# A change to a kernel

A Trainium2 kernel in raw Bass. Each change is traced through the code before it is run; then its result is given, and at the end why.

## The inputs

From the reference program:

~~~python
kernel_name = 'mk_adaln_d1_jaxref_r4_3e8f2e'
~~~

The reference program's inputs, by name, type and shape:

~~~text
L0_attn_x: float32 [4, 512, 512]
L0_attn_Wxproj: float32 [257, 512]
L0_attn_Winproj: float32 [128, 512]
L0_attn_Woutproj: float32 [512, 128]
L0_attn_conv_w: float32 [512, 1, 4]
L0_attn_conv_b: float32 [512]
L0_attn_A_log: float32 [128]
L0_attn_D: float32 [512]
L0_ffn_w_router: float32 [2, 512]
L0_ffn_w_fc: float32 [2, 2048, 512]
L0_ffn_w_proj: float32 [2, 512, 2048]
L0_c: float32 [4, 512]
L0_wmod: float32 [512, 3072]
~~~

## The kernel

This version passes the check below. Parts that the changes do not touch are left out, as marked.

~~~python
import concourse.bass as bass
from concourse import mybir
import numpy as np
from contextlib import ExitStack
F32 = mybir.dt.float32
F32R = mybir.dt.float32r
I32 = mybir.dt.int32
U32 = mybir.dt.uint32
ALU = mybir.AluOpType
ACT = mybir.ActivationFunctionType
P = 128
NB = 4
L = 512
DM = 512
S = 128
TAPS = 4
PAD = TAPS - 1
HID = 2048
NE = 2
TOK = NB * L
KT = DM // P
TJ = L // P
TILE = 256
SUB = TILE // P
NT = TOK // TILE + 1
ROWS = NT * TILE
HB = 256
NHB = HID // HB
HM = HB // P
CH = 8
ROW = DM + 8
MODW = 3 * DM + 8
EPS = 1e-5
NO_TOKEN = 2 * TOK - 1
class Steps:
    def __init__(self, eng, sem):
        self.eng, self.sem, self.n = eng, sem, 0
    def mark(self, ins):
        ins.then_inc(self.sem, 1)
        self.n += 1
        return self.n
    def settle(self):
        self.eng.wait_ge(self.sem, self.n)
    def link(self, ins):
        self.mark(ins)
        self.settle()
def wait(eng, sem, count):
    if isinstance(count, int) and count <= 0:
        return
    eng.wait_ge(sem, count)
def build(nc, x, cT, wmod, wx, win, wout, conv_w, conv_b, A_log, Dvec, w_router, wffn, out):
    with ExitStack() as ctx:
        base = (nc.sbuf_base + 63) // 64 * 64
        def at(name, shape, dt, offset):
            return nc.alloc_sbuf_tensor_at(name, shape, dt, offset=base + offset)
        def sem(name):
            return ctx.enter_context(nc.semaphore(name))
        def psum(name):
            return ctx.enter_context(nc.psum_tensor(name, [P, 512], F32))
        CHB = CH * 512 * 4
        o_raw, o_whi = 0, CHB
        o_wlo = o_whi + CHB + 2 * TJ * ROW * 4
        o_xs = o_wlo + 2 * CHB
        XSB = KT * ROWS * 4
        o_acc = o_xs + 2 * XSB
        AB = HM * TILE * 4
# ... lines 67 to 73 left out
        acc = at("acc", [P, NT * SUB, DM], F32, o_acc)
# ... lines 75 to 77 left out
        relu_h = at("relu_h", [P, HM, TILE], F32, o_a + 2 * AB)
        twice_h = at("twice_h", [P, HM, TILE], F32, o_a + 3 * AB)
        a_full = at("a_full", [P, HM, TILE], F32, o_a + 4 * AB)
        res_row = [[at(f"res_row{o}_{s}", [P, ROW], F32, o_raw + (SUB * o + s) * ROW * 4) for s in range(SUB)] for o in range(2)]
        gb_row = [[at(f"gb_row{o}_{s}", [P, DM], F32, o_whi + (SUB * o + s) * DM * 4) for s in range(SUB)] for o in range(2)]
        res = at("res", [P, 2, TJ, ROW], F32, o_whi + CHB)
        z = at("z", [P, TJ, DM], F32, o_wlo + CHB)
        h2 = at("h2", [P, TJ, DM], F32, o_wlo + CHB + TJ * DM * 4)
        cur = [o_xs]
        def take(name, shape, dt=F32):
            o = cur[0]
            cur[0] += (int(np.prod(shape[1:])) * 4 + 31) // 32 * 32
            assert cur[0] <= o_const, cur[0] - o_const
            return at(name, shape, dt, o)
        o_bc = cur[0]
        bc = take("bc", [P, NB, MODW])
        x_in = take("x_in", [P, 2, TJ, DM])
# ... lines 95 to 101 left out
        hs = take("hs", [P, L])
        hT = take("hT", [P, KT, L + PAD])
        o_xc = cur[0]
        xc = take("xc", [P, 2, KT, L])
        diag = take("diag", [P, NB, KT, P])
        woutg = take("woutg", [P, NB, DM])
# ... lines 108 to 111 left out
        junk = take("junk", [P, DM])
# ... lines 113 to 119 left out
        packed = at("packed", [NB, MODW], F32, o_raw + 4 * DM * 4)
        cur = [o_const]
        top = 229368 - base
        def const(name, shape, dt=F32):
            o = cur[0]
            cur[0] += (int(np.prod(shape[1:])) * 4 + 31) // 32 * 32
            assert cur[0] <= top, cur[0] - top
            return at(name, shape, dt, o)
        ident = const("ident", [P, P])
        before = const("before", [P, P])
        ones = const("ones", [P, P])
        wdiff = const("wdiff", [P, DM])
# ... lines 132 to 150 left out
        st2 = const("st2", [P, TJ, 6])
        mv2 = const("mv2", [P, TJ, 2])
        ve2 = const("ve2", [P, TJ])
# ... lines 154 to 156 left out
        rs2 = const("rs2", [P, TJ])
        nm2 = const("nm2", [P, TJ])
# ... lines 159 to 176 left out
        pT = bank[0:2]
        pB, pC, pD, pX = bank[2:6]
        pR = bank[6:8]
# ... lines 180 to 182 left out
        ga_dram = nc.dram_tensor("ga_rows", [NB, DM], F32, kind="Internal").ap()
        gb_dram = nc.dram_tensor("gb_rows", [NB, DM], F32, kind="Internal").ap()
        mod_dram = nc.dram_tensor("mod_rows", [NB, MODW], F32, kind="Internal").ap()
        rows_dram = nc.dram_tensor("sorted_tokens", [ROWS, DM], F32, kind="Internal").ap()
        res_dram = nc.dram_tensor("sorted_residuals", [ROWS, ROW], F32, kind="Internal").ap()
# ... lines 188 to 195 left out
        s_x = [sem(f"x_landed{b}") for b in range(NB)]
        s_raw = [sem("raw_fc_landed"), sem("raw_proj_landed")]
        s_xs = [sem(f"sorted_landed{i}") for i in range(NT)]
        s_rr = [[sem(f"res_row_landed{o}_{i}") for i in range(SUB)] for o in range(2)]
        s_sc1 = sem("tokens_scattered")
        s_sc2 = sem("residuals_scattered")
        s_gr = [[sem(f"gb_row_landed{o}_{i}") for i in range(SUB)] for o in range(2)]
        s_out = [sem(f"out_scattered{i}") for i in range(SUB)]
        s_pass = sem("waits_passed")
        s_const = sem("pool_consts")
        s_dconst = sem("dve_consts")
# ... lines 207 to 211 left out
        s_mr = sem("mod_row_ready")
# ... lines 213 to 225 left out
        s_hT = sem("hT_ready")
# ... lines 227 to 240 left out
        s_x2 = sem("x2_ready")
        s_ve2 = sem("expert_stats_ready")
        s_l2 = sem("expert_ln_step")
        s_r2 = sem("expert_rstd_guess")
        s_rs2 = sem("expert_rstd_ready")
        s_z2 = sem("z2_ready")
# ... lines 247 to 260 left out
        s_dve = sem("dve_steps")
# ... lines 262 to 272 left out
        s_yy = [sem(f"y_done{s}") for s in range(SUB)]
# ... lines 274 to 276 left out
        s_or = [sem(f"out_row_ready{s}") for s in range(SUB)]
        EARLY = {1: (0, 1, 2), 2: (3, 4, 5), 3: (6, 7)}
        DVE_H2 = (2, 3)
        def h2_by_pool(b):
            return [j for j in range(TJ) if not (b == NB - 1 and j in DVE_H2)]
        block = ctx.enter_context(nc.Block())
        @block.sync
        def _(sp):
            def load_wmod(n, row):
                sp.dma_start(wm[n][:, :, :], wmod[row]).then_inc(s_wm[n], 16)
            def load_x(b):
                wait(sp, s_x2, TJ * (b - 1))
                sp.dma_start(x_in[:, b % 2], x[b]).then_inc(s_x[b], 16)
            sp.dma_start(c_sb[:, :], cT).then_inc(s_c, 16)
            load_wmod(0, 1)
            load_x(0)
            load_wmod(1, 0)
            for dst, src in ((cw[:, :, :], conv_w), (cb[:, :], conv_b), (Dv[:, :], Dvec), (Al[:, :], A_log)):
                sp.dma_start(dst, src).then_inc(s_small, 16)
            for dst, src in ((wx_sb[:, :, :], wx), (win_sb[:, :, :], win), (wout_sb[:, :], wout)):
                sp.dma_start(dst, src).then_inc(s_wt, 16)
            load_wmod(2, 2)
            sp.dma_start(wr[:, :, :].rearrange("p e d -> p (e d)"),
                         w_router.rearrange("e d -> (e d)").partition_broadcast(P)).then_inc(s_wr, 16)
            load_wmod(3, 4)
            load_x(1)
            load_wmod(4, 3)
            load_wmod(5, 5)
            sp.wait_ge(s_mr, 3)
            sp.dma_start(ga_dram, modrow[:, 2, :]).then_inc(s_md, 16)
            sp.wait_ge(s_md, 16)
            for b in range(NB):
                sp.dma_start(ga_bc[:, b, :], ga_dram[b].partition_broadcast(P)).then_inc(s_gbc, 16)
            load_x(2)
            sp.wait_ge(s_mr, 5)
            sp.dma_start(mod_dram, packed[:, :]).then_inc(s_md, 16)
            sp.wait_ge(s_md, 32)
            for b in range(NB):
                sp.dma_start(bc[:, b, :], mod_dram[b].partition_broadcast(P)).then_inc(s_bc[b], 16)
            sp.wait_ge(s_mr, 6)
            sp.dma_start(gb_dram, modrow[:, 3, :]).then_inc(s_md, 16)
            sp.wait_ge(s_md, 48)
            for i in range(2):
                sp.dma_start(raw[:, 4 * i:4 * i + 4], wffn[0][:, 4 * i:4 * i + 4]).then_inc(s_raw[i], 16)
            load_x(3)
            for i in range(2):
                sp.wait_ge(s_whi, 4 * i + 4)
                sp.wait_ge(s_wlo, 4 * i + 4)
                sp.dma_start(raw[:, 4 * i:4 * i + 4], wffn[1, :, 4 * i:4 * i + 4]).then_inc(s_raw[i], 16)
            sp.wait_ge(s_sc1, 16 * (NB * TJ + SUB))
            sp.wait_ge(s_x2, TJ * NB)
            for t in range(NT):
                sp.dma_start(sorted_rows[:, SUB * t:SUB * t + SUB],
                             rows_dram[TILE * t:TILE * t + TILE].rearrange("(s p) d -> p s d", p=P)).then_inc(s_xs[t], 16)
            with sp.Fori(2, NHB) as hb:
                for i in range(2):
                    sp.wait_ge(s_whi, CH * (hb - 1) + 4 * i + 4)
                    sp.wait_ge(s_wlo, CH * (hb - 1) + 4 * i + 4)
                    sp.dma_start(raw[:, 4 * i:4 * i + 4], wffn[hb, :, 4 * i:4 * i + 4]).then_inc(s_raw[i], 16)
            sp.wait_ge(s_whi, CH * NHB)
            sp.wait_ge(s_wlo, CH * NHB)
            sp.wait_ge(s_sc2, 16 * (NB * TJ + SUB))
            for t in range(NT):
                for s in range(SUB):
                    wait(sp, s_out[s], 16 * (t - 1))
                    sp.dma_start(res_row[t % 2][s][:, :], res_dram[TILE * t + P * s:TILE * t + P * s + P, :]).then_inc(s_rr[t % 2][s], 16)
        @block.gpsimd
        def _(pool):
            pool.memset(ident[:, :], 0.0).then_inc(s_const, 1)
# ... lines 346 to 359 left out
            for b in range(NB):
                pool.tensor_tensor(woutg[:, b, :], wout_sb[:, :], ga_bc[:, b, :], ALU.mult).then_inc(s_wg, 1)
            pool.wait_ge(s_mr, 6)
            pool.memset(res[:, :, :, DM:ROW], 0.0).then_inc(s_pad, 1)
            pool.wait_ge(s_pad, 1)
            def low(hb, c):
                pool.wait_ge(s_whi, CH * hb + c + 1)
                pool.tensor_tensor(Wlo[:, hb % 2, c, :], raw[:, c, :], Whi[:, hb % 2, c, :].bitcast(F32),
                                   ALU.subtract).then_inc(s_wlo, 1)
            for b in range(NB):
# ... lines 370 to 381 left out
                for j in range(TJ):
                    if b == NB - 1 and j in DVE_H2:
                        pool.wait_ge(s_h2d, DVE_H2.index(j) + 1)
                    pool.indirect_dma_start(out=rows_dram, out_offset=bass.IndirectOffsetOnAxis(ap=posI[:, j:j + 1], axis=0),
                                            in_=h2[:, j, :], in_offset=None).then_inc(s_sc1, 16)
                if b == NB - 1:
                    pool.wait_ge(s_n0, 2)
                    for g in range(SUB):
                        pool.indirect_dma_start(out=rows_dram, out_offset=bass.IndirectOffsetOnAxis(ap=gapI[:, g:g + 1], axis=0),
                                                in_=gap[:, 0:DM], in_offset=None).then_inc(s_sc1, 16)
                pool.wait_ge(s_tw, b + 1)
                pool.wait_ge(s_tid, b + 1)
                for j in range(TJ):
                    pool.indirect_dma_start(out=res_dram, out_offset=bass.IndirectOffsetOnAxis(ap=posI[:, j:j + 1], axis=0),
                                            in_=res[:, b % 2, j, :], in_offset=None).then_inc(s_sc2, 16)
            for g in range(SUB):
                pool.indirect_dma_start(out=res_dram, out_offset=bass.IndirectOffsetOnAxis(ap=gapI[:, g:g + 1], axis=0),
                                        in_=gap[:, :], in_offset=None).then_inc(s_sc2, 16)
            pool.wait_ge(s_sc1, 16 * (NB * TJ + SUB))
            with pool.Fori(1, NHB) as hb:
                with pool.Fori(0, CH) as c:
                    low(hb, c)
            def gather_gb(t):
                for s in range(SUB):
                    pool.wait_ge(s_rr[t % 2][s], 16 * (t // 2 + 1))
                    wait(pool, s_or[s], t - 1)
                    pool.indirect_dma_start(out=gb_row[t % 2][s][:, :], out_offset=None, in_=gb_dram,
                                            in_offset=bass.IndirectOffsetOnAxis(
                                                ap=res_row[t % 2][s][:, DM + 2:DM + 3].bitcast(I32), axis=0)).then_inc(s_gr[t % 2][s], 16)
            pool.wait_ge(s_yy[SUB - 1], NT * (NHB - 1))
            gather_gb(0)
            gather_gb(1)
            for t in range(NT):
                for s in range(SUB):
                    pool.wait_ge(s_or[s], t + 1)
                    pool.indirect_dma_start(out=out, out_offset=bass.IndirectOffsetOnAxis(
                                                ap=res_row[t % 2][s][:, DM + 1:DM + 2].bitcast(I32), axis=0),
                                            in_=acc[:, SUB * t + s, :], in_offset=None, bounds_check=TOK - 1,
                                            oob_is_err=False).then_inc(s_out[s], 16)
                if t + 2 < NT:
                    gather_gb(t + 2)
            for s in range(SUB):
                pool.wait_ge(s_out[s], 16 * NT)
        @block.scalar
        def _(act):
            def guess1(b):
                act.wait_ge(s_zz, b + 1)
                act.activation(lnv[:, :], ve[:, :], ACT.Ln).then_inc(s_l0, 1)
                act.wait_ge(s_l0, b + 1)
                act.activation(r0[:, :], lnv[:, :], ACT.Exp, scale=-0.5).then_inc(s_r0, 1)
            def normalize1(b):
                act.wait_ge(s_rs, b + 1)
                wait(act, s_zT, KT * b)
                for j in range(TJ):
                    act.activation(z[:, j, :], x_in[:, b % 2, j, :], ACT.Identity, bias=nm[:, j:j + 1],
                                   scale=rs[:, j:j + 1]).then_inc(s_z, 1)
            def modulate1(b):
                wait(act, s_cv, KT * b)
                wait(act, s_pb, 2 * b)
                for k in range(KT):
                    act.wait_ge(s_zT, KT * b + k + 1)
                    act.activation(hT[:, k, PAD:PAD + L], pT[k % 2][:, :], ACT.Identity,
                                   bias=cols[:, 0, k, b:b + 1], scale=cols[:, 1, k, b:b + 1]).then_inc(s_hT, 1)
                wait(act, s_y, TJ * (b - 1))
                for k in range(KT):
                    act.wait_ge(s_hT, KT * b + k + 1)
                    act.activation(xc[:, b % 2, k, :], hT[:, k, PAD:PAD + L], ACT.Identity,
                                   bias=cb[:, k:k + 1], scale=cw[:, k, PAD:TAPS]).then_inc(s_y0, 1)
            def exp_minus_abs(b):
                act.wait_ge(s_pd, b + 1)
                wait(act, s_dl, b)
                act.activation(u[:, :], pD[:, :], ACT.Abs).then_inc(s_ab, 1)
                act.wait_ge(s_ab, b + 1)
                act.activation(u[:, :], u[:, :], ACT.Exp, scale=-1.0).then_inc(s_u, 1)
            def log_part(b):
                act.wait_ge(s_w1, b + 1)
                act.activation(lw[:, :], w1[:, :], ACT.Ln).then_inc(s_lw, 1)
            def decay(b):
                act.wait_ge(s_dl, b + 1)
                wait(act, s_hm, b)
                act.activation(dA[:, :], delta[:, :], ACT.Exp, scale=Acol[:, 0:1]).then_inc(s_dA, 1)
            def guess2(b):
                act.wait_ge(s_ve2, b + 1)
                act.activation(lnv2[:, :], ve2[:, :], ACT.Ln).then_inc(s_l2, 1)
                act.wait_ge(s_l2, b + 1)
                act.activation(r02[:, :], lnv2[:, :], ACT.Exp, scale=-0.5).then_inc(s_r2, 1)
            def normalize2(b):
                act.wait_ge(s_rs2, b + 1)
                wait(act, s_sc1, 16 * TJ * b)
                for j in range(TJ):
                    act.activation(h2[:, j, :], res[:, b % 2, j, 0:DM], ACT.Identity, bias=nm2[:, j:j + 1],
                                   scale=rs2[:, j:j + 1]).then_inc(s_z2, 1)
            def margin_exp(b):
                act.wait_ge(s_al, b + 1)
                act.activation(eal[:, :], al[:, :], ACT.Exp, scale=-1.0).then_inc(s_ea, 1)
            def diagonals(b):
                for k in range(KT):
                    act.activation(diag[:, b, k, :], ident[:, :], ACT.Identity, scale=Dga[:, k, b:b + 1]).then_inc(s_diag, 1)
            def split(hb, c):
                act.activation(Whi[:, hb % 2, c, :], raw[:, c, :], ACT.Copy).then_inc(s_whi, 1)
# ... lines 482 to 500 left out
            for b in range(NB):
# ... lines 502 to 515 left out
                normalize2(b)
                if b + 2 < NB:
                    guess1(b + 2)
                if b == 0:
                    normalize1(b + 2)
                margin_exp(b)
                if 0 < b < NB - 2:
                    normalize1(b + 2)
            def high_rows(t):
                for s in range(SUB * t, SUB * t + SUB):
                    act.wait_ge(s_xt, s + 1)
                    act.activation(XShi[:, :, P * s:P * s + P], xP[s % 2][:, :].rearrange("p (k t) -> p k t", k=KT),
                                   ACT.Copy).then_inc(s_xhi, 1)
            def job(hb, t):
                i = NT * hb + t
                for m in range(HM):
                    act.wait_ge(s_h[m], i + 1)
                    wait(act, s_q[m], i)
                    act.activation(relu_h[:, m, :], hP[m][:, 0:TILE], ACT.Relu).then_inc(s_relu[m], 1)
                for m in range(HM):
                    act.wait_ge(s_q[m], i + 1)
                    wait(act, s_au[m], i)
                    act.activation(ahi[:, m, :], twice_h[:, m, :], ACT.Square, scale=0.5).then_inc(s_ah[m], 1)
                    wait(act, s_al2[m], i)
                    act.activation(a_full[:, m, :], twice_h[:, m, :], ACT.Square, scale=0.5).then_inc(s_af[m], 1)
# ... lines 541 to 561 left out
        def _(pe):
            def mod_row(r):
                wait(pe, s_mr, r - 1)
                if r >= 4:
                    pe.wait_ge(s_x2, TJ)
                pe.wait_ge(s_wm[r], 16)
                for k in range(KT):
                    mm = pe.matmul(pR[r % 2][0:NB, :], sc[:, NB * k:NB * k + NB], wm[r][:, k, :],
                                   start=(k == 0), stop=(k == KT - 1))
                mm.then_inc(s_mm, 1)
            def mod_columns(rows):
                for n in rows:
                    for k in range(KT):
                        o = NB * (KT * n + k)
                        mm = pe.transpose(pX[:, o:o + NB], modrow[0:NB, n, P * k:P * k + P], ident[0:NB, 0:NB])
                mm.then_inc(s_mc, 1)
            def transposes1(b):
                for k in range(KT):
                    wait(pe, s_hT, KT * b + k - 1)
                    for j in range(TJ):
                        if k == 0:
                            pe.wait_ge(s_z, TJ * b + j + 1)
                        mm = pe.transpose(pT[k % 2][:, P * j:P * j + P], z[:, j, P * k:P * k + P], ident[:, :])
                    mm.then_inc(s_zT, 1)
            def delta_product(b):
                wait(pe, s_dl, b)
                for k in range(KT):
                    pe.wait_ge(s_hT, KT * b + k + 1)
                    mm = pe.matmul(pD[:, :], wdb[:, k, :], hT[:, k, PAD:PAD + L], start=(k == 0), stop=(k == KT - 1))
                mm.then_inc(s_pd, 1)
            def B_C_products(b):
                wait(pe, s_hm, b)
                for n, bk in enumerate((pB, pC)):
                    for k in range(KT):
                        mm = pe.matmul(bk[:, :], wx_sb[:, k, S * n:S * n + S], hT[:, k, PAD:PAD + L],
                                       start=(k == 0), stop=(k == KT - 1))
                    mm.then_inc(s_pb, 1)
            def state_product(b):
                for k in range(KT):
                    pe.wait_ge(s_cv, KT * b + k + 1)
                    mm = pe.matmul(pX[:, :], win_sb[:, k, :], xc[:, b % 2, k, :], start=(k == 0), stop=(k == KT - 1))
                mm.then_inc(s_px, 1)
            def mixer_output(b):
                if b == 0:
                    pe.wait_ge(s_mr, 4)
                pe.wait_ge(s_hm, b + 1)
                pe.wait_ge(s_wg, b + 1)
                pe.wait_ge(s_diag, KT * (b + 1))
                for j in range(TJ):
                    if j < 2:
                        wait(pe, s_rk, b)
                    else:
                        pe.wait_ge(s_x2, TJ * b + j - 1)
                    tokens = slice(P * j, P * j + P)
                    pe.matmul(pR[j % 2][:, :], hs[:, tokens], woutg[:, b, :], start=True, stop=False)
                    for m in range(KT):
                        mm = pe.matmul(pR[j % 2][:, P * m:P * m + P], xc[:, b % 2, m, tokens], diag[:, b, m, :],
                                       start=False, stop=(m == KT - 1))
                    mm.then_inc(s_y, 1)
            def prefix(b):
                pe.wait_ge(s_m1, b + 1)
                pe.wait_ge(s_x2, TJ * (b + 1))
                pe.matmul(pR[0][:, 0:TJ], before[:, :], m1[:, :], start=True, stop=True).then_inc(s_pf, 1)
                pe.matmul(pR[1][:, 0:TJ], ones[:, :], m1[:, :], start=True, stop=True).then_inc(s_pf, 1)
            pe.wait_ge(s_silu, 1)
            mod_row(0)
            mod_row(1)
            pe.wait_ge(s_const, 8)
            pe.wait_ge(s_mr, 2)
            mod_columns((0, 1))
            transposes1(0)
# ... lines 633 to 635 left out
            B_C_products(0)
            pe.wait_ge(s_mr, 3)
            pe.wait_ge(s_cols, 1)
            mod_columns((2,))
            pe.wait_ge(s_cols, 2)
            state_product(0)
            mod_row(3)
            for b in range(NB):
                if b + 1 < NB:
                    transposes1(b + 1)
                mixer_output(b)
                if b + 1 < NB:
                    delta_product(b + 1)
                    if b == 0:
                        mod_row(4)
                        mod_row(5)
                    B_C_products(b + 1)
                    state_product(b + 1)
                prefix(b)
            def transpose_rows(t):
                for s in range(SUB * t, SUB * t + SUB):
                    pe.wait_ge(s_xs[t], 16)
                    wait(pe, s_xhi, s - 1)
                    wait(pe, s_xlo, s - 1)
                    for k in range(KT):
                        mm = pe.transpose(xP[s % 2][:, P * k:P * k + P], sorted_rows[:, s, P * k:P * k + P], ident[:, :])
                    mm.then_inc(s_xt, 1)
            PARTS = ((0, 0), (0, 1), (1, 0))
            W, XS, A = (Whi, Wlo), (XShi, XSlo), (ahi, alo)
            def fc(par, hb, t):
                i = NT * hb + t
                def body(e):
                    for m in range(HM):
                        n = 0
                        for k in range(KT):
                            for wp, xp in PARTS:
                                o = HB * (k % 2) + P * m
                                mm = pe.matmul(hP[m][:, 0:TILE], W[wp][:, par, 2 * e + k // 2, o:o + P],
                                               XS[xp][:, k, bass.ds(t * TILE, TILE)],
                                               start=(n == 0), stop=(n == 3 * KT - 1))
                                n += 1
                        mm.then_inc(s_h[m], 1)
# ... lines 678 to 685 left out
                def body(e):
                    for m in range(HM):
                        for s in range(SUB):
                            for n, (ap, wp) in enumerate(PARTS):
                                mm = pe.matmul(yP[s][:, :], A[ap][:, m, P * s:P * s + P], W[wp][:, par, 4 + 2 * e + m, :],
                                               start=(m == 0 and n == 0), stop=(m == HM - 1 and n == 2))
                            if m == HM - 1:
                                mm.then_inc(s_yy[s], 1)
                        if m < HM - 1:
                            mm.then_inc(s_au[m], 1)
# ... lines 696 to 703 left out
            def fc_weights_ready(hb):
                pe.wait_ge(s_whi, CH * hb + CH // 2)
                pe.wait_ge(s_wlo, CH * hb + CH // 2)
            def proj_weights_ready(hb):
                pe.wait_ge(s_whi, CH * (hb + 1))
                pe.wait_ge(s_wlo, CH * (hb + 1))
            def rest_of_block(par, hb, last=False):
                fc(par, hb, 1)
                proj_weights_ready(hb)
                proj(par, hb, 0)
                with pe.Fori(2, NT) as t:
                    fc(par, hb, t)
                    proj(par, hb, t - 1)
                if not last:
                    fc_weights_ready(hb + 1)
                    fc(1 - par, hb + 1, 0)
                proj(par, hb, NT - 1)
# ... lines 721 to 741 left out
        @block.vector
        def _(dve):
            own = Steps(dve, s_dve)
            def stats(rows, stt, mvt, vet, done):
                for j in range(TJ):
                    own.mark(dve.bn_stats(stt[:, j, :], rows(j)))
                own.settle()
                dve.sem_inc(s_pass, 1)
                for j in range(TJ):
                    own.mark(dve.bn_aggr(mvt[:, j, :], stt[:, j, :]))
                own.settle()
                dve.tensor_scalar(vet[:, :], mvt[:, :, 1], EPS, None, ALU.add).then_inc(done, 1)
            def newton(vet, guess, tmp, rst, mvt, nmt, ready):
                own.link(dve.tensor_tensor(tmp[:, :], guess[:, :], guess[:, :], ALU.mult))
                own.link(dve.tensor_tensor(tmp[:, :], tmp[:, :], vet[:, :], ALU.mult))
                own.link(dve.tensor_scalar(tmp[:, :], tmp[:, :], -0.5, 1.5, ALU.mult, ALU.add))
                own.link(dve.tensor_tensor(rst[:, :], guess[:, :], tmp[:, :], ALU.mult))
                dve.scalar_tensor_tensor(nmt[:, :], mvt[:, :, 0], -1.0, rst[:, :], ALU.mult, ALU.mult).then_inc(ready, 1)
            def stats1(b):
                dve.wait_ge(s_x[b], 16)
                wait(dve, s_rs, b)
                stats(lambda j: x_in[:, b % 2, j, :], st, mv, ve, s_zz)
            def newton1(b):
                dve.wait_ge(s_r0, b + 1)
                dve.wait_ge(s_zz, b + 1)
                wait(dve, s_z, TJ * b)
                newton(ve, r0, tt, rs, mv, nm, s_rs)
            def conv(b, tap, ks, done):
                for k in ks:
                    if tap == 0:
                        dve.wait_ge(s_y0, KT * b + k + 1)
                    else:
                        dve.wait_ge(s_dve, done[k])
                    ins = dve.scalar_tensor_tensor(xc[:, b % 2, k, :], hT[:, k, tap:tap + L],
                                                   cw[:, k, tap:tap + 1], xc[:, b % 2, k, :], ALU.mult, ALU.add)
                    if tap < PAD - 1:
                        done[k] = own.mark(ins)
                    else:
                        ins.then_inc(s_cv, 1)
            def softplus_residue(b):
                dve.wait_ge(s_u, b + 1)
                wait(dve, s_lw, b)
                dve.tensor_scalar(w1[:, :], u[:, :], 1.0, None, ALU.add).then_inc(s_w1, 1)
                dve.wait_ge(s_w1, b + 1)
                own.link(dve.scalar_tensor_tensor(u[:, :], w1[:, :], -1.0, u[:, :], ALU.add, ALU.subtract))
            def softplus(b):
                dve.wait_ge(s_lw, b + 1)
                own.link(dve.tensor_tensor(lw[:, :], lw[:, :], u[:, :], ALU.subtract))
                wait(dve, s_dA, b)
                dve.scalar_tensor_tensor(delta[:, :], pD[:, :], 0.0, lw[:, :], ALU.max, ALU.add).then_inc(s_dl, 1)
            def scan(b):
                dve.wait_ge(s_dl, b + 1)
                dve.wait_ge(s_pb, 2 * b + 1)
                own.link(dve.tensor_tensor(Bu[:, :], delta[:, :], pB[:, :], ALU.mult))
                dve.wait_ge(s_px, b + 1)
                dve.tensor_tensor(Bu[:, :], Bu[:, :], pX[:, :], ALU.mult).then_inc(s_bu, 1)
                dve.wait_ge(s_bu, b + 1)
                dve.wait_ge(s_dA, b + 1)
                wait(dve, s_y, TJ * b)
                own.link(dve.tensor_tensor_scan(hs[:, :], dA[:, :], Bu[:, :], 0.0, ALU.mult, ALU.add))
                dve.wait_ge(s_pb, 2 * b + 2)
                dve.tensor_tensor(hs[:, :], hs[:, :], pC[:, :], ALU.mult).then_inc(s_hm, 1)
            def residual(b, j):
                dve.wait_ge(s_y, TJ * b + j + 1)
                dve.tensor_tensor(res[:, b % 2, j, 0:DM], pR[j % 2][:, :], x_in[:, b % 2, j, :], ALU.add).then_inc(s_x2, 1)
            def stats2(b):
                dve.wait_ge(s_x2, TJ * (b + 1))
                wait(dve, s_rs2, b)
                stats(lambda j: res[:, b % 2, j, 0:DM], st2, mv2, ve2, s_ve2)
            def newton2(b):
                dve.wait_ge(s_r2, b + 1)
                dve.wait_ge(s_ve2, b + 1)
                wait(dve, s_z2, TJ * b)
                newton(ve2, r02, tt2, rs2, mv2, nm2, s_rs2)
            def margins(b):
                dve.wait_ge(s_bc[b], 16)
                for j in range(TJ):
                    dve.wait_ge(s_z2, TJ * b + j + 1)
                    dve.tensor_tensor_reduce(junk[:, :], h2[:, j, :], bc[:, b, 2 * DM:3 * DM], 1.0, 0.0, ALU.mult, ALU.add,
                                             lg[:, j:j + 1]).then_inc(s_lg, 1)
                    dve.wait_ge(s_lg, TJ * b + j + 1)
                own.link(dve.tensor_scalar(lg[:, :], lg[:, :], bc[:, b, 3 * DM:3 * DM + 1], None, ALU.add))
                dve.tensor_scalar(m1[:, :], lg[:, :], 0.0, None, ALU.is_gt).then_inc(s_m1, 1)
                dve.scalar_tensor_tensor(al[:, :], lg[:, :], -1.0, lg[:, :], ALU.mult, ALU.max).then_inc(s_al, 1)
            def positions(b):
                dve.wait_ge(s_m1, b + 1)
                own.link(dve.tensor_tensor(pos[:, :], m1[:, :], back[:, TJ * b:TJ * b + TJ], ALU.mult))
                own.link(dve.tensor_tensor(pos[:, :], pos[:, :], tokF[:, TJ * b:TJ * b + TJ], ALU.add))
                dve.wait_ge(s_pf, 2 * b + 2)
                own.link(dve.tensor_tensor_scan(incl[:, :], ones[:, 0:TJ], pR[1][:, 0:TJ], run[:, 0:1], ALU.mult, ALU.add))
                own.mark(dve.tensor_copy(run[:, :], incl[:, TJ - 1:TJ]))
                own.link(dve.tensor_tensor(rank[:, :], incl[:, :], pR[1][:, 0:TJ], ALU.subtract))
                dve.tensor_tensor(rank[:, :], rank[:, :], pR[0][:, 0:TJ], ALU.add).then_inc(s_rk, 1)
                dve.wait_ge(s_rk, b + 1)
                wait(dve, s_sc1, 16 * TJ * b)
                wait(dve, s_sc2, 16 * TJ * b)
                dve.tensor_tensor(posI[:, :], pos[:, :], rank[:, :], ALU.subtract).then_inc(s_pos, 1)
            def top_weight(b):
                dve.wait_ge(s_ea, b + 1)
                own.link(dve.tensor_scalar(den[:, :], eal[:, :], 1.0, None, ALU.add))
                dve.wait_ge(s_pad, 1)
                dve.reciprocal(res[:, b % 2, :, DM:DM + 1], den[:, :].rearrange("p (j o) -> p j o", o=1)).then_inc(s_tw, 1)
            def clamp(g, sg, ab, signal):
                own.link(dve.tensor_scalar(sg, g, 0.0, 2.0, ALU.is_ge, ALU.mult))
                own.link(dve.scalar_tensor_tensor(ab, g, -1.0, g, ALU.mult, ALU.max))
                own.link(dve.tensor_scalar(ab, ab, 0.25, None, ALU.max))
                dve.scalar_tensor_tensor(g, sg, -1.0, ab, ALU.add, ALU.mult).then_inc(signal, 1)
            def mod_row(r, dst, one):
                dve.wait_ge(s_mm, r + 1)
                return dve.tensor_scalar(dst, pR[r % 2][0:NB, :], one, None, ALU.add)
            def clamp_row(n):
                clamp(modrow[0:NB, n, :], junk[0:NB, :], modrow[0:NB, 0, :], s_mr)
            def columns(lo, hi, n):
                dve.wait_ge(s_mc, n)
                return dve.tensor_copy(cols[:, lo:hi, :, :].rearrange("p n k b -> p (n k b)"),
                                       pX[:, KT * NB * lo:KT * NB * hi])
# ... lines 858 to 889 left out
            for k in range(KT):
                dve.tensor_scalar(Dga[:, k, :], cols[:, 2, k, :], Dv[:, k:k + 1], None, ALU.mult).then_inc(s_Dga, 1)
            stats1(1)
            dve.wait_ge(s_wr, 16)
# ... lines 894 to 896 left out
            for b in range(NB):
                nxt = b + 1 < NB
                scan(b)
                if b == 0:
                    own.link(mod_row(3, packed[0:NB, 0:DM], 1.0))
                    dve.tensor_tensor(packed[0:NB, 2 * DM:3 * DM], packed[0:NB, 0:DM], wdiff[0:NB, :], ALU.mult).then_inc(s_mr, 1)
                wait(dve, s_sc2, 16 * TJ * (b - 1))
                taps = {}
                residual(b, 0)
                if nxt:
                    conv(b + 1, 0, (0, 1), taps)
                residual(b, 1)
                if nxt:
                    conv(b + 1, 0, (2, 3), taps)
                residual(b, 2)
                if nxt:
                    conv(b + 1, 1, (0, 1), taps)
                residual(b, 3)
                if nxt:
                    conv(b + 1, 1, (2, 3), taps)
                    conv(b + 1, 2, range(KT), taps)
                stats2(b)
                if nxt:
                    softplus_residue(b + 1)
                    softplus(b + 1)
                newton2(b)
                if b == 0:
                    own.link(mod_row(4, packed[0:NB, DM:2 * DM], 0.0))
                    dve.tensor_tensor_reduce(junk[0:NB, :], packed[0:NB, DM:2 * DM], wdiff[0:NB, :], 1.0, 0.0, ALU.mult,
                                             ALU.add, packed[0:NB, 3 * DM:3 * DM + 1]).then_inc(s_mr, 1)
                    dve.wait_ge(s_mr, 5)
                    own.link(mod_row(5, modrow[0:NB, 3, :], 0.0))
                    clamp_row(3)
                    own.link(dve.tensor_copy(tokF[:, :], tokbat[:, :, 0]))
                    own.link(dve.tensor_scalar(back[:, :], tokF[:, :], -1.0, float(ROWS - 1), ALU.mult, ALU.add))
                if b + 2 < NB:
                    stats1(b + 2)
                if b == 0:
                    newton1(b + 2)
                margins(b)
                if 0 < b < NB - 2:
                    newton1(b + 2)
                positions(b)
                if b == NB - 1:
                    own.link(dve.tensor_scalar(n0f[:, :], run[:, :], -1.0, float(TOK), ALU.mult, ALU.add))
# ... lines 942 to 944 left out
                    for j in DVE_H2:
                        dve.wait_ge(s_lg, TJ * b + j + 1)
                        own.link(dve.tensor_tensor(h2[:, j, :], h2[:, j, :], bc[:, b, 0:DM], ALU.mult))
                        dve.tensor_tensor(h2[:, j, :], h2[:, j, :], bc[:, b, DM:2 * DM], ALU.add).then_inc(s_h2d, 1)
                top_weight(b)
            def low_rows(t):
                for s in range(SUB * t, SUB * t + SUB):
                    dve.wait_ge(s_xhi, s + 1)
                    dve.tensor_tensor(XSlo[:, :, P * s:P * s + P], xP[s % 2][:, :].rearrange("p (k t) -> p k t", k=KT),
                                      XShi[:, :, P * s:P * s + P].bitcast(F32), ALU.subtract).then_inc(s_xlo, 1)
            def twice(hb, t):
                i = NT * hb + t
                for m in range(HM):
                    dve.wait_ge(s_relu[m], i + 1)
                    wait(dve, s_af[m], i)
                    dve.tensor_tensor(twice_h[:, m, :], relu_h[:, m, :], hP[m][:, 0:TILE], ALU.add).then_inc(s_q[m], 1)
            def low(hb, t):
                i = NT * hb + t
                for m in range(HM):
                    dve.wait_ge(s_af[m], i + 1)
                    wait(dve, s_au[m], i)
                    dve.tensor_tensor(alo[:, m, :], a_full[:, m, :], ahi[:, m, :].bitcast(F32),
                                      ALU.subtract).then_inc(s_al2[m], 1)
            def accumulate(mode, hb, t):
                i = NT * hb + t
                for s in range(SUB):
                    dve.wait_ge(s_yy[s], i + 1)
                    sub = acc[:, bass.ds(SUB * t + s, 1), :].rearrange("p o d -> p (o d)")
                    if mode == "first":
                        dve.tensor_copy(sub, yP[s][:, :]).then_inc(s_yu[s], 1)
                    else:
                        dve.tensor_tensor(sub, sub, yP[s][:, :], ALU.add).then_inc(s_yu[s], 1)
            def finish_rows(t):
                for s in range(SUB):
                    sub, row = acc[:, SUB * t + s, :], res_row[t % 2][s]
                    dve.wait_ge(s_yu[s], NT * (NHB - 1) + t + 1)
                    dve.wait_ge(s_rr[t % 2][s], 16 * (t // 2 + 1))
                    dve.wait_ge(s_gr[t % 2][s], 16 * (t // 2 + 1))
                    dve.scalar_tensor_tensor(sub, sub, row[:, DM:DM + 1], gb_row[t % 2][s][:, :], ALU.mult,
                                             ALU.mult).then_inc(s_fin, 1)
                for s in range(SUB):
                    sub, row = acc[:, SUB * t + s, :], res_row[t % 2][s]
                    dve.wait_ge(s_fin, SUB * t + s + 1)
                    dve.tensor_tensor(sub, sub, row[:, 0:DM], ALU.add).then_inc(s_or[s], 1)
            def finish_block(mode, hb):
                twice(hb, 0)
                accumulate(mode, hb - 1, NT - 1)
                low(hb, 0)
# ... lines 993 to 1014 left out
def kernel(**inputs):
# ... lines 1016 to 1018 left out
    def rows(m):
        return m.reshape(m.shape[0] // P, P, -1).transpose(1, 0, 2)
# ... lines 1021 to 1038 left out
    args = [nc.dram_tensor(k, v.shape, mybir.dt.from_np(v.dtype), kind="ExternalInput").ap() for k, v in arrays.items()]
    out = nc.dram_tensor("out", (TOK, DM), F32, kind="ExternalOutput").ap()
# ... lines 1041 to 1044 left out
~~~

## The check

Each version is built for the chip and then run in the instruction-level simulator with its race detector on. The run must end, and the outputs must be finite and agree with the reference within bounds. A version can fail by a data race, a semaphore race, a deadlock, NaN or inf, wrong values, a read of memory that it has not written, or a refusal by the build. The simulator fills memory that was never written with NaN and refuses most reads of bytes that still belong to an earlier tile.

## Change 1, to the kernel above

~~~diff
--- before.py
+++ after.py
@@ -29,6 +29,7 @@
 HM = HB // P
 CH = 8
 ROW = DM + 8
+RING = 4
 MODW = 3 * DM + 8
 EPS = 1e-5
 NO_TOKEN = 2 * TOK - 1
@@ -78,8 +79,8 @@
         relu_h = at("relu_h", [P, HM, TILE], F32, o_a + 2 * AB)
         twice_h = at("twice_h", [P, HM, TILE], F32, o_a + 3 * AB)
         a_full = at("a_full", [P, HM, TILE], F32, o_a + 4 * AB)
-        res_row = [[at(f"res_row{o}_{s}", [P, ROW], F32, o_raw + (SUB * o + s) * ROW * 4) for s in range(SUB)] for o in range(2)]
-        gb_row = [[at(f"gb_row{o}_{s}", [P, DM], F32, o_whi + (SUB * o + s) * DM * 4) for s in range(SUB)] for o in range(2)]
+        res_row = [[at(f"res_row{o}_{s}", [P, ROW], F32, o_raw + (SUB * o + s) * ROW * 4) for s in range(SUB)] for o in range(RING)]
+        gb_row = [[at(f"gb_row{o}_{s}", [P, DM], F32, o_wlo + (SUB * o + s) * DM * 4) for s in range(SUB)] for o in range(RING)]
         res = at("res", [P, 2, TJ, ROW], F32, o_whi + CHB)
         z = at("z", [P, TJ, DM], F32, o_wlo + CHB)
         h2 = at("h2", [P, TJ, DM], F32, o_wlo + CHB + TJ * DM * 4)
@@ -196,10 +197,10 @@
         s_x = [sem(f"x_landed{b}") for b in range(NB)]
         s_raw = [sem("raw_fc_landed"), sem("raw_proj_landed")]
         s_xs = [sem(f"sorted_landed{i}") for i in range(NT)]
-        s_rr = [[sem(f"res_row_landed{o}_{i}") for i in range(SUB)] for o in range(2)]
+        s_rr = [[sem(f"res_row_landed{o}_{i}") for i in range(SUB)] for o in range(RING)]
         s_sc1 = sem("tokens_scattered")
         s_sc2 = sem("residuals_scattered")
-        s_gr = [[sem(f"gb_row_landed{o}_{i}") for i in range(SUB)] for o in range(2)]
+        s_gr = [[sem(f"gb_row_landed{o}_{i}") for i in range(SUB)] for o in range(RING)]
         s_out = [sem(f"out_scattered{i}") for i in range(SUB)]
         s_pass = sem("waits_passed")
         s_const = sem("pool_consts")
@@ -279,6 +280,10 @@
         DVE_H2 = (2, 3)
         def h2_by_pool(b):
             return [j for j in range(TJ) if not (b == NB - 1 and j in DVE_H2)]
+        def z2_by_act(b):
+            return [j for j in range(TJ) if not (b == NB - 1 and j in DVE_H2)]
+        def out_bank(b, j):
+            return pT[j % 2] if b == NB - 1 and j >= 2 else pR[j % 2]
         block = ctx.enter_context(nc.Block())
         @block.sync
         def _(sp):
@@ -336,10 +341,11 @@
             sp.wait_ge(s_whi, CH * NHB)
             sp.wait_ge(s_wlo, CH * NHB)
             sp.wait_ge(s_sc2, 16 * (NB * TJ + SUB))
+            sp.wait_ge(s_yy[SUB - 1], NT * (NHB - 1))
             for t in range(NT):
                 for s in range(SUB):
-                    wait(sp, s_out[s], 16 * (t - 1))
-                    sp.dma_start(res_row[t % 2][s][:, :], res_dram[TILE * t + P * s:TILE * t + P * s + P, :]).then_inc(s_rr[t % 2][s], 16)
+                    wait(sp, s_out[s], 16 * (t - RING + 1))
+                    sp.dma_start(res_row[t % RING][s][:, :], res_dram[TILE * t + P * s:TILE * t + P * s + P, :]).then_inc(s_rr[t % RING][s], 16)
         @block.gpsimd
         def _(pool):
             pool.memset(ident[:, :], 0.0).then_inc(s_const, 1)
@@ -403,23 +409,23 @@
                     low(hb, c)
             def gather_gb(t):
                 for s in range(SUB):
-                    pool.wait_ge(s_rr[t % 2][s], 16 * (t // 2 + 1))
-                    wait(pool, s_or[s], t - 1)
-                    pool.indirect_dma_start(out=gb_row[t % 2][s][:, :], out_offset=None, in_=gb_dram,
+                    pool.wait_ge(s_rr[t % RING][s], 16 * (t // RING + 1))
+                    wait(pool, s_or[s], t - RING + 1)
+                    pool.indirect_dma_start(out=gb_row[t % RING][s][:, :], out_offset=None, in_=gb_dram,
                                             in_offset=bass.IndirectOffsetOnAxis(
-                                                ap=res_row[t % 2][s][:, DM + 2:DM + 3].bitcast(I32), axis=0)).then_inc(s_gr[t % 2][s], 16)
+                                                ap=res_row[t % RING][s][:, DM + 2:DM + 3].bitcast(I32), axis=0)).then_inc(s_gr[t % RING][s], 16)
             pool.wait_ge(s_yy[SUB - 1], NT * (NHB - 1))
-            gather_gb(0)
-            gather_gb(1)
+            for t in range(RING - 1):
+                gather_gb(t)
             for t in range(NT):
                 for s in range(SUB):
                     pool.wait_ge(s_or[s], t + 1)
                     pool.indirect_dma_start(out=out, out_offset=bass.IndirectOffsetOnAxis(
-                                                ap=res_row[t % 2][s][:, DM + 1:DM + 2].bitcast(I32), axis=0),
+                                                ap=res_row[t % RING][s][:, DM + 1:DM + 2].bitcast(I32), axis=0),
                                             in_=acc[:, SUB * t + s, :], in_offset=None, bounds_check=TOK - 1,
                                             oob_is_err=False).then_inc(s_out[s], 16)
-                if t + 2 < NT:
-                    gather_gb(t + 2)
+                if t + RING - 1 < NT:
+                    gather_gb(t + RING - 1)
             for s in range(SUB):
                 pool.wait_ge(s_out[s], 16 * NT)
         @block.scalar
@@ -468,7 +474,7 @@
             def normalize2(b):
                 act.wait_ge(s_rs2, b + 1)
                 wait(act, s_sc1, 16 * TJ * b)
-                for j in range(TJ):
+                for j in z2_by_act(b):
                     act.activation(h2[:, j, :], res[:, b % 2, j, 0:DM], ACT.Identity, bias=nm2[:, j:j + 1],
                                    scale=rs2[:, j:j + 1]).then_inc(s_z2, 1)
             def margin_exp(b):
@@ -516,11 +522,9 @@
                 normalize2(b)
                 if b + 2 < NB:
                     guess1(b + 2)
-                if b == 0:
+                if b + 2 < NB:
                     normalize1(b + 2)
                 margin_exp(b)
-                if 0 < b < NB - 2:
-                    normalize1(b + 2)
             def high_rows(t):
                 for s in range(SUB * t, SUB * t + SUB):
                     act.wait_ge(s_xt, s + 1)
@@ -610,12 +614,15 @@
                 for j in range(TJ):
                     if j < 2:
                         wait(pe, s_rk, b)
+                    elif b < NB - 1:
+                        pe.wait_ge(s_x2, TJ * b + j - 1)
                     else:
-                        pe.wait_ge(s_x2, TJ * b + j - 1)
+                        pe.wait_ge(s_hT, KT * NB)
+                    bank_j = out_bank(b, j)
                     tokens = slice(P * j, P * j + P)
-                    pe.matmul(pR[j % 2][:, :], hs[:, tokens], woutg[:, b, :], start=True, stop=False)
+                    pe.matmul(bank_j[:, :], hs[:, tokens], woutg[:, b, :], start=True, stop=False)
                     for m in range(KT):
-                        mm = pe.matmul(pR[j % 2][:, P * m:P * m + P], xc[:, b % 2, m, tokens], diag[:, b, m, :],
+                        mm = pe.matmul(bank_j[:, P * m:P * m + P], xc[:, b % 2, m, tokens], diag[:, b, m, :],
                                        start=False, stop=(m == KT - 1))
                     mm.then_inc(s_y, 1)
             def prefix(b):
@@ -638,16 +645,17 @@
             pe.wait_ge(s_cols, 1)
             mod_columns((2,))
             pe.wait_ge(s_cols, 2)
+            mod_row(3)
             state_product(0)
-            mod_row(3)
             for b in range(NB):
                 if b + 1 < NB:
                     transposes1(b + 1)
                 mixer_output(b)
                 if b + 1 < NB:
+                    if b == 0:
+                        mod_row(4)
                     delta_product(b + 1)
                     if b == 0:
-                        mod_row(4)
                         mod_row(5)
                     B_C_products(b + 1)
                     state_product(b + 1)
@@ -742,9 +750,11 @@
         @block.vector
         def _(dve):
             own = Steps(dve, s_dve)
+            z2_done = {}
             def stats(rows, stt, mvt, vet, done):
-                for j in range(TJ):
-                    own.mark(dve.bn_stats(stt[:, j, :], rows(j)))
+                if rows is not None:
+                    for j in range(TJ):
+                        own.mark(dve.bn_stats(stt[:, j, :], rows(j)))
                 own.settle()
                 dve.sem_inc(s_pass, 1)
                 for j in range(TJ):
@@ -803,20 +813,31 @@
                 dve.tensor_tensor(hs[:, :], hs[:, :], pC[:, :], ALU.mult).then_inc(s_hm, 1)
             def residual(b, j):
                 dve.wait_ge(s_y, TJ * b + j + 1)
-                dve.tensor_tensor(res[:, b % 2, j, 0:DM], pR[j % 2][:, :], x_in[:, b % 2, j, :], ALU.add).then_inc(s_x2, 1)
+                dve.tensor_tensor(res[:, b % 2, j, 0:DM], out_bank(b, j)[:, :], x_in[:, b % 2, j, :], ALU.add).then_inc(s_x2, 1)
             def stats2(b):
                 dve.wait_ge(s_x2, TJ * (b + 1))
                 wait(dve, s_rs2, b)
-                stats(lambda j: res[:, b % 2, j, 0:DM], st2, mv2, ve2, s_ve2)
+                rows = lambda j: res[:, b % 2, j, 0:DM]
+                if b == NB - 1:
+                    own.mark(dve.bn_stats(st2[:, TJ - 1, :], rows(TJ - 1)))
+                    rows = None
+                stats(rows, st2, mv2, ve2, s_ve2)
             def newton2(b):
                 dve.wait_ge(s_r2, b + 1)
                 dve.wait_ge(s_ve2, b + 1)
                 wait(dve, s_z2, TJ * b)
                 newton(ve2, r02, tt2, rs2, mv2, nm2, s_rs2)
             def margins(b):
+                if b == 0:
+                    newton1(b + 2)
                 dve.wait_ge(s_bc[b], 16)
                 for j in range(TJ):
-                    dve.wait_ge(s_z2, TJ * b + j + 1)
+                    if j == 1 and 0 < b < NB - 2:
+                        newton1(b + 2)
+                    if j in z2_by_act(b):
+                        dve.wait_ge(s_z2, TJ * b + j + 1)
+                    else:
+                        dve.wait_ge(s_dve, z2_done[j])
                     dve.tensor_tensor_reduce(junk[:, :], h2[:, j, :], bc[:, b, 2 * DM:3 * DM], 1.0, 0.0, ALU.mult, ALU.add,
                                              lg[:, j:j + 1]).then_inc(s_lg, 1)
                     dve.wait_ge(s_lg, TJ * b + j + 1)
@@ -906,36 +927,48 @@
                 if nxt:
                     conv(b + 1, 0, (0, 1), taps)
                 residual(b, 1)
+                if b == NB - 1:
+                    dve.wait_ge(s_x2, TJ * b + 1)
+                    own.mark(dve.bn_stats(st2[:, 0, :], res[:, b % 2, 0, 0:DM]))
                 if nxt:
                     conv(b + 1, 0, (2, 3), taps)
                 residual(b, 2)
+                if b == NB - 1:
+                    dve.wait_ge(s_x2, TJ * b + 2)
+                    own.mark(dve.bn_stats(st2[:, 1, :], res[:, b % 2, 1, 0:DM]))
                 if nxt:
                     conv(b + 1, 1, (0, 1), taps)
                 residual(b, 3)
+                if b == NB - 1:
+                    dve.wait_ge(s_x2, TJ * b + 3)
+                    own.mark(dve.bn_stats(st2[:, 2, :], res[:, b % 2, 2, 0:DM]))
                 if nxt:
                     conv(b + 1, 1, (2, 3), taps)
                     conv(b + 1, 2, range(KT), taps)
+                if b == 0:
+                    own.link(mod_row(4, packed[0:NB, DM:2 * DM], 0.0))
+                    dve.tensor_tensor_reduce(junk[0:NB, :], packed[0:NB, DM:2 * DM], wdiff[0:NB, :], 1.0, 0.0, ALU.mult,
+                                             ALU.add, packed[0:NB, 3 * DM:3 * DM + 1]).then_inc(s_mr, 1)
+                    dve.wait_ge(s_mr, 5)
                 stats2(b)
                 if nxt:
                     softplus_residue(b + 1)
                     softplus(b + 1)
                 newton2(b)
                 if b == 0:
-                    own.link(mod_row(4, packed[0:NB, DM:2 * DM], 0.0))
-                    dve.tensor_tensor_reduce(junk[0:NB, :], packed[0:NB, DM:2 * DM], wdiff[0:NB, :], 1.0, 0.0, ALU.mult,
-                                             ALU.add, packed[0:NB, 3 * DM:3 * DM + 1]).then_inc(s_mr, 1)
-                    dve.wait_ge(s_mr, 5)
                     own.link(mod_row(5, modrow[0:NB, 3, :], 0.0))
                     clamp_row(3)
                     own.link(dve.tensor_copy(tokF[:, :], tokbat[:, :, 0]))
                     own.link(dve.tensor_scalar(back[:, :], tokF[:, :], -1.0, float(ROWS - 1), ALU.mult, ALU.add))
+                if b == NB - 1:
+                    dve.wait_ge(s_rs2, b + 1)
+                    dve.wait_ge(s_sc1, 16 * TJ * b)
+                    for j in DVE_H2:
+                        z2_done[j] = own.mark(dve.tensor_scalar(h2[:, j, :], res[:, b % 2, j, 0:DM], rs2[:, j:j + 1],
+                                                                nm2[:, j:j + 1], ALU.mult, ALU.add))
                 if b + 2 < NB:
                     stats1(b + 2)
-                if b == 0:
-                    newton1(b + 2)
                 margins(b)
-                if 0 < b < NB - 2:
-                    newton1(b + 2)
                 positions(b)
                 if b == NB - 1:
                     own.link(dve.tensor_scalar(n0f[:, :], run[:, :], -1.0, float(TOK), ALU.mult, ALU.add))
@@ -976,14 +1009,14 @@
                         dve.tensor_tensor(sub, sub, yP[s][:, :], ALU.add).then_inc(s_yu[s], 1)
             def finish_rows(t):
                 for s in range(SUB):
-                    sub, row = acc[:, SUB * t + s, :], res_row[t % 2][s]
+                    sub, row = acc[:, SUB * t + s, :], res_row[t % RING][s]
                     dve.wait_ge(s_yu[s], NT * (NHB - 1) + t + 1)
-                    dve.wait_ge(s_rr[t % 2][s], 16 * (t // 2 + 1))
-                    dve.wait_ge(s_gr[t % 2][s], 16 * (t // 2 + 1))
-                    dve.scalar_tensor_tensor(sub, sub, row[:, DM:DM + 1], gb_row[t % 2][s][:, :], ALU.mult,
+                    dve.wait_ge(s_rr[t % RING][s], 16 * (t // RING + 1))
+                    dve.wait_ge(s_gr[t % RING][s], 16 * (t // RING + 1))
+                    dve.scalar_tensor_tensor(sub, sub, row[:, DM:DM + 1], gb_row[t % RING][s][:, :], ALU.mult,
                                              ALU.mult).then_inc(s_fin, 1)
                 for s in range(SUB):
-                    sub, row = acc[:, SUB * t + s, :], res_row[t % 2][s]
+                    sub, row = acc[:, SUB * t + s, :], res_row[t % RING][s]
                     dve.wait_ge(s_fin, SUB * t + s + 1)
                     dve.tensor_tensor(sub, sub, row[:, 0:DM], ALU.add).then_inc(s_or[s], 1)
             def finish_block(mode, hb):
~~~

### Trace

1. The hunks, in order.
 - `RING = 4` is added.
 - `res_row` goes to 4x2 slots at `o_raw`. `gb_row` goes to 4x2 slots and moves from `o_whi` to `o_wlo`.
 - `s_rr` and `s_gr` go to 4x2 semaphores.
 - `z2_by_act` and `out_bank` are new; `out_bank` gives `pT[j % 2]` for b=3, j>=2.
 - SP gains `wait_ge(s_yy[1], 63)`, and its ring waits change.
 - Pool's `gather_gb`, its prologue and its lookahead use RING.
 - ACT: `normalize2` skips j=2,3 at b=3, and `normalize1(b+2)` comes before `margin_exp`.
 - PE: `mixer_output` changes banks and waits. `mod_row(3)` moves before `state_product(0)`, and `mod_row(4)` before `delta_product(1)`.
 - DVE: `stats` accepts None. At b=3 `bn_stats` runs early and DVE writes z2 for j=2,3. `newton1` moves into `margins`, row 4 moves before `stats2(0)`, and `finish_rows` uses RING.

2. Bytes of the rings. CHB = 8*512*4 = 16384. A `res_row` slot is 520*4 = 2080 bytes, so 8 slots take 16640 and the last covers 14560..16640. That passes the end of `raw` by 256 bytes and enters `o_whi`, the start of Whi parity 0. `gb_row` takes 8*2048 = 16384 bytes from `o_wlo`, exactly one CHB, so it ends where `z` begins (`o_wlo + CHB`). The two rings do not meet. The placement of Whi and Wlo is in left-out lines; `o_xs = o_wlo + 2 * CHB` and the indexing `hb % 2` fit parity 0 lying first.

3. Is Whi parity 0 still read when `res_row[3][1]` lands? NT = 9 and NHB = 8, so the last block, hb=7, uses parity 1, and parity 0 ends with hb=6. `s_yy[1]` reaches 63 = 9*7 on `proj(…,6,8)`, and SP now waits for exactly that before any row load. Every fc of hb=6 precedes that proj in PE order, and the Trainium skill on TensorE says that matmuls complete in program order. The `fc(1 - par, hb + 1, 0)` placed between them reads parity 1. The Pool reads of Whi and raw are covered by `s_wlo >= 64`, the ACT writes by `s_whi >= 64`. Closed by the new SP wait.

4. Is Wlo parity 0 free for `gb_row`? Pool waits for `s_yy[1] >= 63` before the first gather, and its own writes of that half were consumed by PE before that. Closed.

5. Ring counts. SP at t=0..3 has a wait of at most 0 and loads at once. At t=4 it needs `s_out[s] >= 16`, scatter 0, the last reader of slot 0. At t=8 it needs 80, five scatters, t=0..4, and slot 0 last held t=4. `s_rr[0]` is expected at 16, 32, 48 for t=0, 4, 8. Gather t=4 waits for `s_or >= 1`, gather t=8 for `s_or >= 5`; both mean that the old slot's second DVE pass is done. The index read of gather t precedes `s_gr`, then `s_or`, then scatter t, so a reload is ordered behind it too.

6. Can the ring deadlock? Pool issues gathers 0,1,2, then scatter 0, gather 3, scatter 1, gather 4. Gather 4 needs row load 4, which needs scatter 0, already issued. The last gather is 8 at t=5 and needs scatter 4, also issued. `finish_rows(3)` needs gather 3, issued after scatter 0. No cycle.

7. Can several increments meet an `s_out` wait? SP at t=4 wants scatter 0 while scatters 1 to 3 may be in flight on that semaphore. The Trainium skill on DMA warns that a shared semaphore can fill from a later transfer. The old ring had the same form: at t it wanted scatter t-2 while t-1 could be in flight. Does the larger depth add something? Scatter 1 follows `s_or >= 2`, without a wait for scatter 0, before and after the change. The hazard is of one kind with more transfers, so it remains a small risk rather than a new fault. `s_rr` and `s_gr` keep one transfer in flight per slot.

8. Banks at b=3. `mixer_output(3)` writes pT[0] and pT[1] for j=2,3. Prior readers are ACT's `modulate1(3)`; the wait `s_hT >= 16` covers all four, and `delta_product(3)` already needed 16, so nothing new can block. `start=True` on the full 512 columns clears the bank, and `residual` reads through the same `out_bank`. The next writers on possible aliases are `transpose_rows` and later fc (bank names left out). They sit behind `s_xs[0]`, for which SP waited `s_x2 >= 16`. For pR, j=0,1 wait for `s_rk >= 3`, and `prefix(3)` waits for `s_x2 >= 16`. Closed.

9. Early `bn_stats` at b=3. Rows 0,1,2 are read after `s_x2` reaches 13, 14, 15, and row 3 after 16. Is st2 still read by block 2? Its `bn_aggr` calls were settled inside `stats`. mv2 and ve2 are still written only after `s_rs2 >= 3`. All four st2 entries are marked before `own.settle()`. Closed.

10. z2 on DVE. rs2 and nm2 are covered by `wait_ge(s_rs2, 4)`, and the rs2 write was linked earlier. The old h2[2], h2[3] were scattered once `s_sc1 >= 192`, all of blocks 0..2; block 3's scatters need `positions(3)`, later on DVE. Both [P,1] scalars are F32, so they share one dtype, as the Trainium skill on VectorE demands of two pointer scalars. mult then add gives x*rs+nm, the same as the ACT form. `margins` waits for `s_z2` 13 and 14, then `s_dve` at `z2_done[2]`, `z2_done[3]`, filled just before.

11. Does anyone expect `s_z2 = 16`? Printed waits reach 12 (`newton2(3)`), 13 and 14. The Pool h2 lines are left out; `margins` must read h2 before Pool changes it, and the printed DVE counterpart waits for `s_lg`. No printed wait demands 16. Whi parity 1 overlays `res`, and DVE now reads `res` for z2. DVE waits for those marks in `margins`, before `top_weight(3)`, which the last residual scatters need. The gate of the hb=1 splits is left out.

12. `normalize1` and `newton1`. b=0: `newton1(2)` needs `s_r0 >= 3` from `guess1(2)`, which follows `normalize2(0)`, which needs `newton2(0)`; all earlier. b=1: at j=1 `newton1(3)` needs `s_r0 >= 4`, and `guess1(3)` needs `stats1(3)`, before `margins`. ACT's `normalize1(3)` needs `s_rs >= 4` and `s_zT >= 12`; `transposes1(2)` precedes `mixer_output(1)`. ACT reaches `margin_exp(1)` only after it, and DVE needs `s_ea` only in `top_weight`. No cycle.

13. `mod_row` moves. `mod_row(3)` needs `s_mr >= 2` and its weights, and precedes DVE's read in order. `mod_row(4)` needs `s_x2 >= 4`. Can DVE reach `residual(0,3)` without `delta_product(1)`? The convs between need `s_y0`, hence hT(1) from `transposes1(1)`, issued before the mixer. Yes, subject to the left-out ACT order. DVE then waits for `s_mm >= 5` before `stats2(0)`, and `s_mr` still counts 4, 5, 6. Is the earlier store of `packed` and load of `bc` safe? SP already waited for `s_x2 >= 4`. The DVE steps that now follow s_mr=5 use buffers live in every block, as bc is, while `mod_row(5)` was never ordered before s_mr=5.

14. Weighing. No certain fault appears. The riskiest new access is `res_row[3][1]` spilling 256 bytes into Whi parity 0, closed by `sp.wait_ge(s_yy[SUB - 1], NT * (NHB - 1))`. What remains is the deeper sharing of `s_out` and the left-out Pool and ACT lines. The forecast is a pass.

Verdict before the run: it passes the check (chance of passing: 87 in 100).

### Result

The version failed with a semaphore race.

~~~text
SemaphoreRace: Pool (I-594) increments semaphore 149:out_scattered0 from 16 to 32 and is not ordered after SP (I-258)'s wait for it >= 16, which can be met by Pool (I-578) (incremented it to 16) and also by this update: on hardware the wait may pass after either.
~~~

## Trying a fix

Step 7 found this and dismissed it: scatter 1 raises `out_scattered0` from 16 to 32, unordered against SP's wait for 16 before load 4. Formerly `gather_gb(2)` ordered them; now only `gather_gb(3)` intervenes. Two semaphores alternating by `t % 2` separate neighbours, keeping depth and lookahead.

~~~diff
--- before.py
+++ after.py
@@ -202,5 +202,5 @@
         s_sc2 = sem("residuals_scattered")
         s_gr = [[sem(f"gb_row_landed{o}_{i}") for i in range(SUB)] for o in range(RING)]
-        s_out = [sem(f"out_scattered{i}") for i in range(SUB)]
+        s_out = [[sem(f"out_scattered{o}_{i}") for i in range(SUB)] for o in range(2)]
         s_pass = sem("waits_passed")
         s_const = sem("pool_consts")
@@ -345,5 +345,5 @@
             for t in range(NT):
                 for s in range(SUB):
-                    wait(sp, s_out[s], 16 * (t - RING + 1))
+                    wait(sp, s_out[t % 2][s], 16 * ((t - RING) // 2 + 1))
                     sp.dma_start(res_row[t % RING][s][:, :], res_dram[TILE * t + P * s:TILE * t + P * s + P, :]).then_inc(s_rr[t % RING][s], 16)
         @block.gpsimd
@@ -424,9 +424,10 @@
                                                 ap=res_row[t % RING][s][:, DM + 1:DM + 2].bitcast(I32), axis=0),
                                             in_=acc[:, SUB * t + s, :], in_offset=None, bounds_check=TOK - 1,
-                                            oob_is_err=False).then_inc(s_out[s], 16)
+                                            oob_is_err=False).then_inc(s_out[t % 2][s], 16)
                 if t + RING - 1 < NT:
                     gather_gb(t + RING - 1)
             for s in range(SUB):
-                pool.wait_ge(s_out[s], 16 * NT)
+                for o in range(2):
+                    pool.wait_ge(s_out[o][s], 16 * ((NT + 1 - o) // 2))
         @block.scalar
         def _(act):
~~~

Scatter t+2 is the next increment on scatter t's semaphore. Before it, Pool issues `gather_gb(t + 4)`, which waits for load t+4, issued after SP's wait. Loads 4 to 8 wait for 16, 16, 32, 32, 48; the final counts are 80 and 64. Two more semaphores are needed and should fit. Wrong values hidden behind the race, resting on left-out lines, are the main remaining risk, but a pass is likely. Chance of passing: 88 in 100.

The patched version passed the check.

The pass bears out the cause for the printed program, though not on a chip, where the patched version was not run. It cures the race, keeps all of the change and costs two more semaphores. Two parities suffice because the lookahead is RING - 1. The forecast's "Before it, Pool issues `gather_gb(t + 4)`" holds only up to t=4; for later t no load waits on scatter t.

## Why change 1 failed

By the settled rule for waits, an uncounted increment is safe when it is ordered after the wait, or after the increments that the wait counted. Before the change the first held: `pool.wait_ge(s_rr[t % 2][s], 16 * (t // 2 + 1))` in gather 2 put scatter 1 behind row load 2, which SP issued after its wait.

On a chip the early wait is real (not run). Harm is unclear: load 4 would overwrite indices that scatter 0 may already have consumed.

The trace in hindsight. Step 7 met the right semaphore and closed it wrongly: "The old ring had the same form: at t it wanted scatter t-2 while t-1 could be in flight." It checked only that scatter 1 does not wait for scatter 0. It did not ask whether scatter 1 waits, through other queues, for SP's wait. In the old code it did, so t-1 could not be in flight before the wait passed. Its "scatters 1 to 3 may be in flight" was false as well: `gather_gb(4)` stands before scatter 2 and waits for load 4, so of these only scatter 1 can be in flight before SP's wait at t=4 has passed.

The diff changes the distance to `t + RING - 1`, one short of the ring. Step 6 even wrote the order "scatter 0, gather 3, scatter 1, gather 4", and step 5 that SP loads at once for t=0..3. Together these two facts show the race.

Step 5 was also wrong to read a count of 16 as scatter 0, and 80 as "five scatters, t=0..4": a later scatter's increments may be among them. Step 14 then carried a race forward as a small risk.

To carry over. When a ring is deepened or its lookahead changes while one semaphore counts DMAs across all slots, check for each partial-count wait that every increment it does not count is ordered after that wait or after the increments that it counts, and look for the old chain that did so.
